# A change to a kernel

A Trainium2 kernel in raw Bass. Each change is traced through the code before it is run; then its result is given, and at the end why.

## The inputs

From the reference program:

~~~python
kernel_name = 'mk_macaron_d1_jaxref_r8_b28879'
_drawn_inputs = setup_inputs
def setup_inputs(seed: int=0):
    np.random.seed(seed)
    _w = jnp.asarray
    def _L0_attn_setup():
        import jax, jax.numpy as jnp
        import numpy as np
        D_MODEL = 256
        D_HEAD = 128
        N_HEADS = 16
        D_LATENT = 64
        B = 2
        S = 256
        key = jax.random.key(seed)
        ks = jax.random.split(key, 6)
        sc = 0.02
        return {'x': jax.random.normal(ks[0], (B, S, D_MODEL), jnp.float32), 'W_down': jax.random.normal(ks[1], (D_LATENT, D_MODEL), jnp.float32) * sc, 'W_uk': jax.random.normal(ks[2], (N_HEADS * D_HEAD, D_LATENT), jnp.float32) * sc, 'W_uv': jax.random.normal(ks[3], (N_HEADS * D_HEAD, D_LATENT), jnp.float32) * sc, 'W_q': jax.random.normal(ks[4], (N_HEADS * D_HEAD, D_MODEL), jnp.float32) * sc, 'W_o': jax.random.normal(ks[5], (D_MODEL, N_HEADS * D_HEAD), jnp.float32) * sc}
    _L0_attn_in = _L0_attn_setup()
    def _L0_ffn_setup():
        import jax, jax.numpy as jnp
        import numpy as np
        import math
        NUM_EXPERTS = 12
        TOP_K = 2
        CAP_FACTOR = 1.25
        key = jax.random.key(seed)
        k0, k1, k2, k3, k4 = jax.random.split(key, 5)
        B, S, H, F = (4, 512, 256, 32)
        hidden_states = jax.random.normal(k0, (B, S, H), jnp.float32)
        gate_w = jax.random.normal(k1, (NUM_EXPERTS, H), jnp.float32) * 0.02
        w1 = jax.random.normal(k2, (NUM_EXPERTS, F, H), jnp.float32) * 0.02
        w2 = jax.random.normal(k3, (NUM_EXPERTS, H, F), jnp.float32) * 0.02
        w3 = jax.random.normal(k4, (NUM_EXPERTS, F, H), jnp.float32) * 0.02
        return dict(hidden_states=hidden_states, gate_w=gate_w, w1=w1, w2=w2, w3=w3)
    _L0_ffn_in = _L0_ffn_setup()
    _d = {'L0_attn_x': _L0_attn_in['x'], 'L0_attn_W_down': _L0_attn_in['W_down'], 'L0_attn_W_uk': _L0_attn_in['W_uk'], 'L0_attn_W_uv': _L0_attn_in['W_uv'], 'L0_attn_W_q': _L0_attn_in['W_q'], 'L0_attn_W_o': _L0_attn_in['W_o'], 'L0_ffn_gate_w': _L0_ffn_in['gate_w'], 'L0_ffn_w1': _L0_ffn_in['w1'], 'L0_ffn_w2': _L0_ffn_in['w2'], 'L0_ffn_w3': _L0_ffn_in['w3']}
    _x0 = _d['L0_attn_x']
    _d['L0_attn_x'] = jax.random.normal(jax.random.fold_in(jax.random.key(seed), 1), (2, 512, 256), dtype=_x0.dtype)
    del _x0
    return _d
def setup_inputs(seed=0):
    import zlib
    import numpy as np
    out = dict(_drawn_inputs(seed))
    spreads = {}
    factors = {'L0_attn_W_down': 7.206,
     'L0_attn_W_uk': 8.0,
     'L0_attn_W_uv': 6.324,
     'L0_attn_W_q': 8.0,
     'L0_attn_W_o': 6.436,
     'L0_ffn_gate_w': 8.0,
     'L0_ffn_w1': 8.0,
     'L0_ffn_w2': 8.0,
     'L0_ffn_w3': 8.0}
    for name, (base, spread) in spreads.items():
        noise = np.random.default_rng([zlib.crc32(name.encode()), seed]).standard_normal(out[name].shape)
        drawn = base * np.exp(spread * noise) if base else spread * noise
        out[name] = jnp.asarray(drawn.astype(out[name].dtype))
    for name, factor in factors.items():
        out[name] = (out[name] * factor).astype(out[name].dtype)
    return out
~~~

## The kernel

This version passes the check below. Parts that the changes do not touch are left out, as marked.

~~~python
import concourse.bass as bass
from concourse import mybir
from contextlib import ExitStack
def bass_macaron_moe_mla_moe(
    nc: bass.Bass,
    x_in: bass.AP,
    W_down: bass.AP,
    W_uk: bass.AP,
    W_uv: bass.AP,
    W_q: bass.AP,
    W_o: bass.AP,
    gate_w: bass.AP,
    w1: bass.AP,
    w2: bass.AP,
    w3: bass.AP,
    out: bass.AP,
):
    F32 = mybir.dt.float32
    BF16 = mybir.dt.bfloat16
    FP16 = mybir.dt.float16
    I32 = mybir.dt.int32
    ALU = mybir.AluOpType
    ACT = mybir.ActivationFunctionType
    AX = mybir.AxisListType
    P = 128
    B, SEQ, D = x_in.shape
    T = B * SEQ
    NB = T // P
    SB = SEQ // P
    DC = D // P
    HALF = T // 2
    HB = HALF // P
    E, F, _ = w1.shape
    EF = E * F
    FC = EF // P
    EPC = P // F
    CAP = -(-T * 5 // (E * 4))
    LAT = W_down.shape[0]
    H = W_uk.shape[0] // P
    NP = H // 2
    SCALE = 1.0 / float(P) ** 0.5
    EPS = 1e-5
    HUGE = 1.5e38
    FAR = 3.4e38
    HEAD_UNITS = [[(0, 2, 0), (0, 0, 3 * P)], [(0, 3, 0)], [(0, 1, 0), (1, 1, 2 * P)],
                  [(1, 2, 0), (1, 0, 3 * P)], [(1, 3, 0)]]
    HU = len(HEAD_UNITS)
    UNITS = 2 * HU
    LAST_UNIT = [2, 4]
    SCORE_BANK = [0, 1, 7, 2, 0, 1, 2, 0, 1, 7]
    HELD_BY = [-3, -2, -1, -4, 0, 1, 3, 4, 5, None]
    Y_BANK = [0, 1, 2, 3, 4, 6, 0, 1]
    XT_BANK = [[6, 7], [4, 7]]
    M_BANK = [4, 5, 4, 5]
    N_BANK = [7, 6, 5, 3]
    LAT_BANK = [2, 1]
    FIRST_QUERY_BANK = [4, 0]
    OUT_BANK = [2, 0, 1, 7, 3, 2, 5, 4]
    x_d = x_in.rearrange("b s d -> (b s) d").rearrange("(n p) d -> p n d", p=P)
    out_d = out.rearrange("b s d -> (b s) d").rearrange("(n p) d -> p n d", p=P)
    ctx = ExitStack()
    with ctx:
        def sb(name, shape, dt):
            return ctx.enter_context(nc.sbuf_tensor(name, shape, dt))
        def sem(name):
            return ctx.enter_context(nc.semaphore(name))
        ident = sb("ident", [P, P], F32)
        identb = sb("identb", [P, P], BF16)
        tri = sb("tri", [P, P], BF16)
        onesb = sb("onesb", [P, P], BF16)
        maskneg = sb("maskneg", [P, SB * P], BF16)
        rank_i = sb("rank_i", [P, NB, E], I32)
        rank = sb("rank", [P, NB, E], F32)
        sel = sb("sel", [P, FC, P], BF16)
        X = sb("X", [P, NB, D], F32)
        xn = sb("xn", [P, NB, D], F32)
        xT = sb("xT", [P, DC, HALF], F32)
        xT_hi = sb("xT_hi", [P, DC, T], FP16)
        xT_lo = sb("xT_lo", [P, DC, T], FP16)
        st = sb("st", [P, NB, 6], F32)
        mv = sb("mv", [P, NB, 2], F32)
# ... lines 82 to 90 left out
        def within_cT(size, dt):
            at = taken[0]
            taken[0] += size * (2 if dt == F32 else 1)
            assert taken[0] <= NP * 2 * NB * P
            piece = cT_flat[:, at:taken[0]]
            return piece.bitcast(F32) if dt == F32 else piece
        hT_hi = within_cT(FC * T, BF16).rearrange("p (j t) -> p j t", j=FC)
        hT_lo = within_cT(FC * T, BF16).rearrange("p (j t) -> p j t", j=FC)
# ... lines 99 to 137 left out
        c_lo = ffn_buf[:, :, :].rearrange("p a n -> p (a n)").bitcast(BF16).rearrange("p (i n c) -> p i n c", i=NP, n=NB)
        Mq = [sb("Mq_hi", [P, DC, H, LAT], BF16), sb("Mq_lo", [P, DC, H, LAT], BF16)]
        Nv = [sb("Nv_hi", [P, NP, D], BF16), sb("Nv_lo", [P, NP, D], BF16)]
        latT_hi = sb("latT_hi", [P, T], BF16)
# ... lines 142 to 152 left out
        bank = [ctx.enter_context(nc.psum_tensor(f"bank{i}", [P, 512], F32)) for i in range(8)]
# ... lines 154 to 200 left out
        n_lo = sem("n_lo")
# ... lines 202 to 205 left out
        u_ps = sem("u_ps")
        u_taken = sem("u_taken")
        u_hi = sem("u_hi")
        u_lo = sem("u_lo")
# ... lines 210 to 212 left out
        prob_ready = sem("prob_ready")
# ... lines 214 to 224 left out
        cT_early = sem("cT_early")
# ... lines 226 to 231 left out
        def weight_splits():
            for n, wT in enumerate((w1T, w3T)):
                for c in range(DC):
                    yield bank[2 * n + c][:, 0:EF], [t[:, c, :] for t in wT]
            yield bank[4][:, 0:2 * D], [t[:, 0:2, :].rearrange("p j d -> p (j d)") for t in w2T]
            yield bank[5][:, 0:D], [t[:, 2, :] for t in w2T]
            src = bank[5][:, D:D + DC * LAT].rearrange("p (c l) -> p c l", c=DC)
            yield src.unsqueeze(2).to_broadcast([P, DC, 2, LAT]), [t[:, :, :, :] for t in wdT]
        N_W = 2 * DC + 3
        GATE_AT = D + DC * LAT
        def turned_lat(part):
            return bank[6][:, :].bitcast(BF16).rearrange("p (n r l) -> p n r l", n=NB, r=2)[:, :, part, :]
        def tokens(t):
            return slice(t * HALF, (t + 1) * HALF)
        def blk(n):
            return slice(n * P, (n + 1) * P)
        def beyond(i, j):
            return isinstance(i, int) and i * UNITS + j >= NP * UNITS
        @block.sync
        def _(sp):
# ... lines 252 to 267 left out
            def transpose_context(i, first, until, done):
                for part, c in enumerate((c_hi, c_lo)):
                    sp.dma_start_transpose(cT[:, i, part, first:until, :],
                                           c[:, i, first:until, :].rearrange("p n c -> p (n c)")).then_inc(done, 16)
            for i in range(NP):
                for t in range(2):
                    for part, ready in enumerate((u_hi, u_lo)):
                        sp.wait_ge(ready, i * 2 + (t + 1))
                        for side in range(2):
                            sp.dma_start(uc[LAT * part:LAT * (part + 1), i * 2 + side:i * 2 + side + 1, tokens(t)],
                                         stage[LAT * side:LAT * (side + 1), part:part + 1, tokens(t)]).then_inc(u_moved[t], 16)
                if i >= 2:
                    sp.wait_ge(clo_ready, B + 2 * B * (i - 1))
# ... lines 281 to 292 left out
        def _(pool):
# ... lines 294 to 318 left out
            def wo_low(c, part):
                pool.wait_ge(wo_hi, 2 * c + part // 2 + 1)
                cols = slice(part * (H * P // 4), (part + 1) * (H * P // 4))
                nc.gpsimd.tensor_tensor(wo_hl[1][:, c, cols], wo[:, c, cols], wo_hl[0][:, c, cols], ALU.subtract).then_inc(wo_lo, 1)
# ... lines 323 to 364 left out
            def divide_context(i, side):
                for b in range(B):
                    of_head = slice(LAT * side, LAT * (side + 1))
                    pool.wait_ge(rsum_ready, i * (2 * B) + (side * B + b + 1))
                    pool.wait_ge(ctx_free, i * (2 * B) + (side * B + B + b + 1))
                    nc.gpsimd.tensor_tensor(cst[:, b, :, :], craw[:, b, :, 0:LAT],
                                            rsum[:, b, :].unsqueeze(2).to_broadcast([P, SB, LAT]), ALU.mult).then_inc(cst_ready, 1)
                    pool.wait_ge(cst_ready, i * (2 * B) + (side * B + b + 1))
                    hi, lo = (c[:, bass.ds(i, 1), SB * b:SB * (b + 1), of_head].rearrange("p i n l -> p (i n) l") for c in (c_hi, c_lo))
                    nc.gpsimd.tensor_copy(hi, cst[:, b, :, :]).then_inc(chi_ready, 1)
                    pool.wait_ge(chi_ready, i * (2 * B) + (side * B + b + 1))
                    nc.gpsimd.tensor_tensor(lo, cst[:, b, :, :], hi, ALU.subtract).then_inc(clo_ready, 1)
            def split_second_queries(i):
                pool.wait_ge(u_moved[1], i * 64)
                pool.wait_ge(u_taken, i)
                nc.gpsimd.tensor_copy(stage[:, 0, tokens(1)], u_raw[:, :]).then_inc(u_hi, 1)
                pool.wait_ge(u_hi, i * 2 + 2)
                nc.gpsimd.tensor_tensor(stage[:, 1, tokens(1)], u_raw[:, :], stage[:, 0, tokens(1)], ALU.subtract).then_inc(u_lo, 1)
            for i in range(NP - 1):
                split_second_queries(i + 1)
# ... lines 385 to 389 left out
        def _(act):
            act.dma_start(X[:, HB // 2:HB, :], x_d[:, HB // 2:HB, :]).then_inc(ld["x0"], 16)
            act.dma_start(w1n[:, :, :], w1.rearrange("e f d -> (e f) d").rearrange("(j p) d -> p j d", p=P)).then_inc(ld["w1"], 16)
            act.dma_start(X[:, HB:NB, :], x_d[:, HB:NB, :]).then_inc(ld["x1"], 16)
            def layernorm_std(i, t):
                act.wait_ge(var_ready[i], t + 1)
                half = slice(t * HB, (t + 1) * HB)
                nc.scalar.activation(std[:, half], ve[:, half], ACT.Sqrt).then_inc(std_ready[i], 1)
            def wo_high(c, half):
                act.wait_ge(ld[f"wo{c}"], 16)
                cols = slice(half * (H * P // 2), (half + 1) * (H * P // 2))
                nc.scalar.copy(wo_hl[0][:, c, cols], wo[:, c, cols]).then_inc(wo_hi, 1)
            def split_xT(L, t):
                for c in range(DC):
                    act.wait_ge(xT_ps[2 * L], DC * t + c + 1)
                    nc.scalar.copy(xT_hi[:, c, tokens(t)], bank[XT_BANK[t][c]][:, :]).then_inc(xThi_ready[2 * L], 1)
                if t == 0:
                    for c in range(DC):
                        nc.scalar.copy(xT[:, c, :], bank[XT_BANK[0][c]][:, :]).then_inc(xT_32[L], 1)
            def ffn(L):
                def copy_h1(s):
                    act.wait_ge(h_ps[L], s + 1)
                    if s >= 2:
                        act.wait_ge(z_ready[L], s - 1)
                    nc.scalar.copy(h1c[:, s % 2, :], bank[2 * (s % 2)][:, :]).then_inc(h1_ready[L], 1)
                def silu(s):
                    t, j = divmod(s, FC)
                    act.wait_ge(z_ready[L], s + 1)
                    nc.scalar.activation(g[:, j, tokens(t)], g[:, j, tokens(t)], ACT.Silu).then_inc(silu_ready[L], 1)
                def split_h(s):
                    t, j = divmod(s, FC)
                    act.wait_ge(hw_ready[L], s + 1)
                    nc.scalar.copy(hT_hi[:, j, tokens(t)], g[:, j, tokens(t)]).then_inc(hThi_ready[L], 1)
                copy_h1(0)
                if L == 0:
# ... lines 425 to 429 left out
                if L == 0:
                    wo_high(0, 1)
                act.wait_ge(dlt_ready[L], 1)
                nc.scalar.activation(share[:, 0, :], dlt[:, :], ACT.Tanh, scale=-0.5)
                nc.scalar.activation(share[:, 1, :], dlt[:, :], ACT.Tanh, scale=0.5).then_inc(share_ready[L], 1)
# ... lines 435 to 453 left out
            for k, (src, dst) in enumerate(weight_splits()):
                act.wait_ge(w_ps, N_W if k >= N_W - 2 else k + 1)
                nc.scalar.copy(dst[0], src).then_inc(w_hi, 1)
                if k == 2 * DC - 1:
                    split_xT(0, 0)
                    layernorm_std(0, 1)
            ffn(0)
            act.wait_ge(ld["wuv"], 16)
            nc.scalar.copy(wuv_hl[0][:, :, :], wuv[:, :, :]).then_inc(wuv_hi, 1)
            layernorm_std(1, 0)
            def split_fold(k):
                act.wait_ge(m_ps, k + 1)
                hg, c = divmod(k, DC)
                nc.scalar.activation(Mq[0][:, c, 8 * hg:8 * hg + 8, :].rearrange("p h l -> p (h l)"), bank[M_BANK[k]][:, :],
                                     ACT.Copy, scale=SCALE).then_inc(m_hi, 1)
            def split_tokens(k):
                t, c = divmod(k, DC)
                act.wait_ge(xT_ps[1], k + 1)
                nc.scalar.copy(xT_hi[:, c, tokens(t)], bank[k][:, :]).then_inc(xThi_ready[1], 1)
            def split_W_q(half):
                heads = slice(H // 4 * half, H // 4 * (half + 1))
                nc.scalar.copy(wq_hl[0][:, heads, :], wq[:, H // 2:H, :][:, heads, :]).then_inc(wq_hi, 1)
            split_fold(0)
            layernorm_std(1, 1)
            nc.scalar.activation(warm[:, :], ident[:, 0:1], ACT.Exp)
            act.wait_ge(woT_ready, 16 * 2 * DC)
            act.wait_ge(ld["wq"], 16)
            split_fold(1)
            for k in range(DC):
                split_tokens(k)
            split_W_q(0)
            def split_N(k):
                act.wait_ge(n_ps, k + 1)
                nc.scalar.copy(Nv[0][:, 2 * k:2 * k + 2, :].rearrange("p h d -> p (h d)"), bank[N_BANK[k]][:, :]).then_inc(n_hi, 1)
            def take_queries(i):
                act.wait_ge(u_lo, i * 2)
                act.wait_ge(u_ps, i * 2 + 2)
                nc.scalar.copy(u_raw[:, :], bank[7][:, :]).then_inc(u_taken, 1)
            def split_queries(i, t):
                if not isinstance(i, int):
                    act.wait_ge(u_moved[t], i * 64)
                act.wait_ge(u_ps, i * 2 + (t + 1))
                nc.scalar.copy(stage[:, 0, tokens(t)], bank[FIRST_QUERY_BANK[t] if isinstance(i, int) and i == 0 else 7][:, :]).then_inc(u_hi, 1)
            def exponent(i, j):
                u = j % UNITS
                act.wait_ge(max_ready, i * UNITS + (j + 1))
                for n, (b, q, at) in enumerate(HEAD_UNITS[u % HU]):
                    cols = slice(at, at + P * (q + 1))
                    last = nc.scalar.activation(prob[:, u % 2, cols], bank[SCORE_BANK[u]][:, cols], ACT.Exp,
                                                bias=nmax[:, u, n:n + 1], scale=-1.0)
                last.then_inc(prob_ready, 1)
            def split(i, j):
                act.wait_ge(pT_ps, i * UNITS + (j + 1))
                nc.scalar.copy(pT_hi[:, j % 2, :], bank[3 + j % 2][:, :]).then_inc(pThi_ready, 1)
            def attention_step(i, j, queries=True):
                if not beyond(i, j + 3):
                    exponent(i, j + 3)
                if queries and j == 1:
                    split_queries(i + 1, 0)
                if queries and j == 3:
                    take_queries(i + 1)
                if not beyond(i, j + 2):
                    split(i, j + 2)
            def split_latents(t):
                act.wait_ge(lat_ps, t + 1)
                nc.scalar.copy(latT_hi[:, tokens(t)], bank[LAT_BANK[t]][:, :]).then_inc(lat_hi, 1)
            split_N(0)
            for k in range(DC, 2 * DC):
                split_tokens(k)
            split_N(1)
            split_W_q(1)
            act.wait_ge(ld["wuk"], 16)
            nc.scalar.copy(wuk_hl[0], wuk[:, H // 2:H, :]).then_inc(wq_hi, 1)
            split_N(2)
            split_queries(0, 0)
            split_latents(0)
            split_queries(0, 1)
            split_latents(1)
            split_N(3)
            split_fold(2)
            exponent(0, 0)
            exponent(0, 1)
            split_fold(3)
            split(0, 0)
            exponent(0, 2)
            split(0, 1)
            attention_step(0, 0)
            with act.Fori(0, NP - 1) as i:
                for j in range(1, UNITS + 1):
                    attention_step(i, j)
            for j in range(1, UNITS - 2):
                attention_step(NP - 1, j, queries=False)
            def split_last_context(b):
                act.wait_ge(ctx_free, (H - 1) * B + B + b + 1)
                nc.scalar.copy(c_hi[:, NP - 1, SB * b:SB * (b + 1), LAT:2 * LAT], cst[:, b, :, :]).then_inc(chi_last, 1)
            split_last_context(0)
            split_last_context(1)
            layernorm_std(2, 0)
            split_xT(1, 0)
            layernorm_std(2, 1)
            ffn(1)
        @block.vector
        def _(dve):
            steps = [0]
            def link(ins):
                steps[0] += 1
                ins.then_inc(dve_step, 1)
                dve.wait_ge(dve_step, steps[0])
            def variances(i, t):
                half = range(HB * t, HB * (t + 1))
                if i == 0:
                    dve.wait_ge(ld[f"x{t}"], 16 * (2 - t))
                for n in half:
                    nc.vector.bn_stats(st[:, n, :], X[:, n, :]).then_inc(st_ready, 1)
                aggregate(i, t)
            def statistics(k, n, waited):
                dve.wait_ge(x_added[k], waited)
                nc.vector.bn_stats(st[:, bass.ds(n, 1), :].rearrange("p a s -> p (a s)"),
                                   X[:, bass.ds(n, 1), :].rearrange("p a d -> p (a d)")).then_inc(st_ready, 1)
            def aggregate(i, t):
                half = range(HB * t, HB * (t + 1))
                dve.wait_ge(st_ready, NB * i + HB * (t + 1))
                for n in half:
                    last = nc.vector.bn_aggr(mv[:, n, :], st[:, n, :])
                link(last)
                nc.vector.tensor_scalar_add(ve[:, HB * t:HB * (t + 1)], mv[:, HB * t:HB * (t + 1), 1], EPS).then_inc(var_ready[i], 1)
            def normalise_tokens(i, t):
                dve.wait_ge(std_ready[i], t + 1)
                link(nc.vector.reciprocal(rstd[:, HB * t:HB * (t + 1)], std[:, HB * t:HB * (t + 1)]))
                for n in range(HB * t, HB * (t + 1)):
                    nc.vector.tensor_scalar(xn[:, n, :], X[:, n, :], mv[:, n, 0:1], rstd[:, n:n + 1],
                                            ALU.subtract, ALU.mult).then_inc(xn_ready[i], 1)
            def split_xT(L):
                for c in range(DC):
                    dve.wait_ge(xThi_ready[2 * L], DC + c + 1)
                    nc.vector.tensor_tensor(xT_lo[:, c, tokens(1)], bank[XT_BANK[1][c]][:, :], xT_hi[:, c, tokens(1)],
                                            ALU.subtract).then_inc(xTlo_ready[2 * L], 1)
            def split_weights(ks):
                for k, (src, dst) in enumerate(weight_splits()):
                    if k in ks:
                        dve.wait_ge(w_hi, N_W if k >= N_W - 2 else k + 1)
                        nc.vector.tensor_tensor(dst[1], src, dst[0], ALU.subtract).then_inc(w_lo, 1)
            def over_experts(v):
                return v.unsqueeze(2).to_broadcast([P, NB, E])
            def choose(L, src, k):
                link(nc.vector.reduce_max(top[:, k, :], src, AX.X))
                link(nc.vector.tensor_tensor(eq[:, :, :], src, over_experts(top[:, k, :]), ALU.is_equal))
                link(nc.vector.tensor_tensor(tb[:, :, :], eq[:, :, :], rank[:, :, :], ALU.mult))
                link(nc.vector.reduce_max(tr[:, k, :], tb[:, :, :], AX.X))
                nc.vector.tensor_tensor(chosen[:, k, :, :], tb[:, :, :], over_experts(tr[:, k, :]),
                                        ALU.is_equal).then_inc(chosen_ready[L], 1)
                dve.wait_ge(chosen_ready[L], k + 1)
            def ffn(L):
                def product(s):
                    t, j = divmod(s, FC)
                    dve.wait_ge(h1_ready[L], s + 1)
                    nc.vector.tensor_tensor(g[:, j, tokens(t)], h1c[:, s % 2, :], bank[2 * (s % 2) + 1][:, :],
                                            ALU.mult).then_inc(z_ready[L], 1)
                def weigh(s):
                    t, j = divmod(s, FC)
                    dve.wait_ge(wexp_ps[L], s + 1)
                    dve.wait_ge(silu_ready[L], s + 1)
                    nc.vector.tensor_tensor(g[:, j, tokens(t)], g[:, j, tokens(t)], bank[5 + 2 * (s % 2)][:, :],
                                            ALU.mult).then_inc(hw_ready[L], 1)
                def split_h(s):
                    t, j = divmod(s, FC)
                    dve.wait_ge(hThi_ready[L], s + 1)
                    nc.vector.tensor_tensor(hT_lo[:, j, tokens(t)], g[:, j, tokens(t)], hT_hi[:, j, tokens(t)],
                                            ALU.subtract).then_inc(hTlo_dve[L], 1)
                product(0)
# ... lines 624 to 686 left out
            def split_fold(k):
                dve.wait_ge(m_hi, k + 1)
                hg, c = divmod(k, DC)
                hi, lo = (m[:, c, 8 * hg:8 * hg + 8, :].rearrange("p h l -> p (h l)") for m in Mq)
                nc.vector.scalar_tensor_tensor(out=lo, in0=bank[M_BANK[k]][:, :], scalar=SCALE, in1=hi,
                                               op0=ALU.mult, op1=ALU.subtract).then_inc(m_lo, 1)
            def split_tokens(k):
                t, c = divmod(k, DC)
                dve.wait_ge(xThi_ready[1], k + 1)
                nc.vector.tensor_tensor(xT_lo[:, c, tokens(t)], bank[k][:, :], xT_hi[:, c, tokens(t)],
                                        ALU.subtract).then_inc(xTlo_ready[1], 1)
            for k in range(2):
# ... lines 699 to 701 left out
            def split_N(k):
                dve.wait_ge(n_hi, k + 1)
                hi, lo = (m[:, 2 * k:2 * k + 2, :].rearrange("p h d -> p (h d)") for m in Nv)
                nc.vector.tensor_tensor(lo, bank[N_BANK[k]][:, :], hi, ALU.subtract).then_inc(n_lo, 1)
            def split_queries(i, t):
                dve.wait_ge(u_hi, i * 2 + (t + 1))
                nc.vector.tensor_tensor(stage[:, 1, tokens(t)], bank[FIRST_QUERY_BANK[t] if isinstance(i, int) and i == 0 else 7][:, :], stage[:, 0, tokens(t)],
                                        ALU.subtract).then_inc(u_lo, 1)
            def row_max(i, j):
                u = j % UNITS
                dve.wait_ge(const_step, 2)
                dve.wait_ge(s_ps, i * UNITS + (j + 1))
                parts = HEAD_UNITS[u % HU]
                src = bank[SCORE_BANK[u]]
                for n, (b, q, at) in enumerate(parts):
                    last = nc.vector.tensor_tensor_reduce(
                        out=src[:, at:at + P * (q + 1)], in0=src[:, at:at + P * (q + 1)], in1=maskneg[:, SEQ - P * (q + 1):SEQ],
                        scale=-1.0, scalar=FAR, op0=ALU.add, op1=ALU.min, accum_out=nmax[:, u, n:n + 1])
                last.then_inc(max_ready, 1)
            def split(i, j):
                dve.wait_ge(pThi_ready, i * UNITS + (j + 1))
                nc.vector.tensor_tensor(pT_lo[:, j % 2, :], bank[3 + j % 2][:, :], pT_hi[:, j % 2, :],
                                        ALU.subtract).then_inc(pTlo_ready, 1)
            def take_context(i, side, b):
                src = bank[5 + b][:, 0:SB * (LAT + 1)].rearrange("p (q l) -> p q l", q=SB)
                dve.wait_ge(clo_ready, i * (2 * B) + (side * B + 1 + b))
                dve.wait_ge(ctx_ps, i * (2 * B) + (side * B + b + 1))
                nc.vector.tensor_copy(craw[:, b, :, :], src).then_inc(ctx_free, 1)
            def invert_sums(i, side):
                dve.wait_ge(ctx_free, i * (2 * B) + (side * B + 2 * B))
                nc.vector.reciprocal(rsum[:, :, :], craw[:, :, :, LAT]).then_inc(rsum_ready, B)
            def normalise_last(b):
                src = bank[5 + b][:, 0:SB * (LAT + 1)].rearrange("p (q l) -> p q l", q=SB)
                dve.wait_ge(clo_ready, (H - 1) * B + 1 + b)
                dve.wait_ge(ctx_ps, (H - 1) * B + b + 1)
                nc.vector.reciprocal(rsum[:, b, :], src[:, :, LAT]).then_inc(rsum_ready, 1)
                dve.wait_ge(rsum_ready, (H - 1) * B + b + 1)
                nc.vector.tensor_tensor(cst[:, b, :, :], src[:, :, 0:LAT],
                                        rsum[:, b, :].unsqueeze(2).to_broadcast([P, SB, LAT]), ALU.mult).then_inc(ctx_free, 1)
            def attention_step(i, j, queries=True):
                side, unit = divmod(j - 1, HU)
                if j and unit in LAST_UNIT:
                    take_context(i, side, LAST_UNIT.index(unit))
                if not beyond(i, j + 1):
                    split(i, j + 1)
                if not beyond(i, j + 4):
                    row_max(i, j + 4)
                if queries and j == 1:
                    split_queries(i + 1, 0)
                if j and unit == LAST_UNIT[-1]:
                    invert_sums(i, side)
            def split_latents(t):
                dve.wait_ge(lat_hi, t + 1)
                nc.vector.tensor_tensor(latT_lo[:, tokens(t)], bank[LAT_BANK[t]][:, :], latT_hi[:, tokens(t)],
                                        ALU.subtract).then_inc(lat_lo, 1)
            for k in range(2):
                split_N(k)
            split_queries(0, 0)
            split_N(2)
            split_latents(0)
            split_queries(0, 1)
            split_latents(1)
            split_N(3)
            split_fold(2)
            row_max(0, 0)
            row_max(0, 1)
            dve.wait_ge(lat_ps, 3)
            for part in range(2):
                last = nc.vector.tensor_copy(lat[:, :, part * (LAT + 1):part * (LAT + 1) + LAT], turned_lat(part))
            last.then_inc(lat_ready, 1)
            split_fold(3)
            row_max(0, 2)
            split(0, 0)
            row_max(0, 3)
            attention_step(0, 0)
            for i in range(NP - 1):
                for j in range(1, UNITS + 1):
                    attention_step(i, j)
            for j in range(1, UNITS - 2):
                attention_step(NP - 1, j, queries=False)
            def split_last_context(b):
                dve.wait_ge(chi_last, b + 1)
                hi, lo = (c[:, NP - 1, SB * b:SB * (b + 1), LAT:2 * LAT] for c in (c_hi, c_lo))
                nc.vector.tensor_tensor(lo, cst[:, b, :, :], hi, ALU.subtract).then_inc(clo_last, 1)
            def add_attention(n):
                dve.wait_ge(attn_ps, n + 1)
                nc.vector.tensor_tensor(X[:, n, :], X[:, n, :], bank[OUT_BANK[n]][:, 0:D], ALU.add).then_inc(x_added[1], 1)
            normalise_last(0)
            split(NP - 1, UNITS - 1)
            split_last_context(0)
            normalise_last(1)
            split_last_context(1)
            for n in range(NB):
                add_attention(n)
                statistics(1, n, n + 1)
# ... lines 797 to 805 left out
        def _(pe):
            mm = nc.tensor.matmul
            def split_product(dst, left, right, K, start=True, stop=True):
                terms = [(0, 0, k) for k in range(K)] + [(0, 1, k) for k in range(K)] + [(1, 0, k) for k in range(K)]
                for n, (a, b, k) in enumerate(terms):
                    last = mm(dst, left(k)[a], right(k)[b], start=start and n == 0, stop=stop and n == len(terms) - 1)
                return last
            def transpose_xn(i, t, banks):
                pe.wait_ge(xn_ready[i], HB * (t + 1))
                for c in range(DC):
                    for n in range(HB):
                        last = nc.tensor.transpose(bank[banks[c]][:, blk(n)], xn[:, HB * t + n, blk(c)], ident[:, :])
                    last.then_inc(xT_ps[i], 1)
# ... lines 819 to 833 left out
            def ffn(L):
                HIDDEN = [(0, n, w, k) for n in range(2) for w in range(2) for k in range(DC)]
                HI = len(HIDDEN)
                HIDDEN += [(1, n, 0, k) for n in range(2) for k in range(DC)]
                def hidden(s, first=0, until=len(HIDDEN)):
                    t, j = divmod(s, FC)
                    for m in range(first, until):
                        part, n, w, k = HIDDEN[m]
                        if m == 0:
                            pe.wait_ge(xThi_ready[2 * L], DC * (t + 1))
                            if s >= 2:
                                pe.wait_ge(z_ready[L], s - 1)
                        if L == 0 and s == 0 and m < HI and k == 0:
                            if (n, w) == (0, 0):
                                pe.wait_ge(w_lo, DC)
                            if n == 1:
                                pe.wait_ge((w_hi, w_lo)[w], 2 * DC)
                        if m == HI:
                            pe.wait_ge(xTlo_ready[2 * L], DC * (t + 1))
                        last = mm(bank[2 * (s % 2) + n][:, :], (w1T, w3T)[n][w][:, k, blk(j)],
                                  (xT_hi, xT_lo)[part][:, k, tokens(t)],
                                  start=(part == 0 and w == 0 and k == 0), stop=(part == 1 and k == DC - 1))
                    if until == len(HIDDEN):
                        last.then_inc(h_ps[L], 1)
                def spread(s):
                    t, j = divmod(s, FC)
                    if s >= 2:
                        pe.wait_ge(hw_ready[L], s - 1)
                    mm(bank[5 + 2 * (s % 2)][:, :], sel[:, j, :], wgtT[:, tokens(t)], start=True, stop=True).then_inc(wexp_ps[L], 1)
                def logits(n):
                    if n % HB == 0:
# ... lines 865 to 877 left out
                def second_half():
                    if L == 0:
                        pe.wait_ge(w_lo, 2 * DC + 1)
                    else:
                        pe.wait_ge(x_added[1], NB)
                    pe.wait_ge(xT_32[L], DC)
                    transpose_xn(2 * L, 1, XT_BANK[1])
                FIRST, SECOND = (slice(k * NB * E, (k + 1) * NB * E) for k in range(2))
                def rank_within(k, start, stop):
                    pe.wait_ge(chosen_ready[L], k + 1)
                    dst = bank[5][:, (FIRST, SECOND)[k]]
                    picks = chosen[:, k, :, :].rearrange("p n e -> p (n e)")
                    mm(dst, tri[:, :], picks, start=start, stop=False)
                    for n in range(1, NB):
                        last = mm(dst[:, n * E:NB * E], onesb[:, :], picks[:, 0:(NB - n) * E], start=False, stop=stop and n == NB - 1)
                    return last
                def positions_of_first():
                    pe.wait_ge(chosen_ready[L], 1)
                    blank = wgt_hl[:, 0:3, P // 2:P]
                    mm(bank[5][:, 0:2 * NB * E].rearrange("p (n c) -> p n c", n=3), tri[:, :], blank, start=True, stop=False)
                    rank_within(0, False, False)
                    for n in range(NB):
                        mm(bank[5][:, SECOND].rearrange("p (n e) -> p n e", n=NB), onesb[:, :],
                           chosen[:, 0, n, :].unsqueeze(1).to_broadcast([P, NB, E]), start=False, stop=False)
                def positions():
                    rank_within(1, False, True).then_inc(pos_ps[L], 1)
                def transpose_weights():
                    pe.wait_ge(wgt_ready[L], 1)
                    for n in range(NB):
                        last = nc.tensor.transpose(bank[6][:, :].bitcast(BF16)[:, blk(n)], wgt_hl[:, n, :], identb[:, :])
                    last.then_inc(wgtT_ps[L], 1)
# ... lines 909 to 933 left out
                for n in range(NB):
# ... lines 935 to 942 left out
                    for part, wparts in ((0, (0, 1)), (1, (0,))):
# ... lines 944 to 946 left out
                        for w in wparts:
                            for k in range(FC):
                                last = mm(bank[Y_BANK[n]][:, 0:D], (hT_hi, hT_lo)[part][:, k, blk(n)], w2T[w][:, k, :],
                                          start=(part == 0 and w == 0 and k == 0), stop=(part == 1 and k == FC - 1))
                    last.then_inc(y_ps[L], 1)
            pe.wait_ge(ones_ready, 1)
            for _ in range(12):
                mm(bank[7][:, :], onesb[:, :], onesb[:, :].unsqueeze(1).to_broadcast([P, 512 // P, P]), start=True, stop=True)
            pe.wait_ge(const_step, 2)
            for n, (wn, key) in enumerate(((w1n, "w1"), (w3n, "w3"))):
# ... lines 957 to 965 left out
            def fold_W_q(k):
                hg, c = divmod(k, DC)
                if hg == 0 and M_BANK[k] in Y_BANK:
                    pe.wait_ge(x_added[0], Y_BANK.index(M_BANK[k]) + 1)
                for h in range(8):
                    dst = bank[M_BANK[k]][:, LAT * h:LAT * (h + 1)]
                    if hg == 0:
                        last = mm(dst, wq[:, h, blk(c)], wuk[:, h, :], start=True, stop=True)
                    else:
                        last = split_product(dst, lambda _: [w[:, h, blk(c)] for w in wq_hl], lambda _: [w[:, h, :] for w in wuk_hl], 1)
                last.then_inc(m_ps, 1)
            for k in range(2):
                fold_W_q(k)
            pe.wait_ge(x_added[0], NB)
            def fold_W_o(k):
                for h in range(4):
                    side = h % 2
                    last = split_product(bank[N_BANK[k]][LAT * side:LAT * (side + 1), D * (h // 2):D * (h // 2 + 1)],
                                         lambda _: [w[:, 4 * k + h, :] for w in wuv_hl],
                                         lambda _: [w[:, 4 * k + h, :] for w in woT], 1)
                last.then_inc(n_ps, 1)
            def queries(i, t):
                first = isinstance(i, int) and i == 0
                if not first:
                    pe.wait_ge(u_lo, i * 2 + t)
                split_product(bank[FIRST_QUERY_BANK[t] if first else 7][:, :],
                              lambda k: [m[:, k, bass.ds(i * 2, 2), :].rearrange("p h l -> p (h l)") for m in Mq],
                              lambda k: [xT_hi[:, k, tokens(t)], xT_lo[:, k, tokens(t)]], DC).then_inc(u_ps, 1)
            def scores(i, j):
                u = j % UNITS
                first_use = {0: 0, 2: 1}
                if u in first_use:
                    pe.wait_ge(u_moved[first_use[u]], i * 64 + 64 * (j // UNITS + 1))
                if HELD_BY[u] is None:
                    if not (isinstance(i, int) and i == NP - 1):
                        pe.wait_ge(u_taken, i + 1)
                else:
                    held = HELD_BY[u] + j - u
                    if not (isinstance(i, int) and i * UNITS + held < 0):
                        pe.wait_ge(prob_ready, i * UNITS + (held + 1))
                dst = bank[SCORE_BANK[u]]
                for n, (b, q, at) in enumerate(HEAD_UNITS[u % HU]):
                    cols = slice(at, at + P * (q + 1))
                    keys = slice(SEQ * b, SEQ * b + P * (q + 1))
                    queries_of = uc[:, i * 2 + j // HU, SEQ * b + P * q:SEQ * b + P * (q + 1)]
                    mm(dst[:, cols], queries_of, latT_hi[:, keys], start=True, stop=False)
                    last = mm(dst[:, cols], queries_of, latT_lo[:, keys], start=False, stop=True)
                last.then_inc(s_ps, 1)
            def transposes(i, j):
                pe.wait_ge(prob_ready, i * UNITS + (j + 1))
                if not (isinstance(i, int) and i == 0 and j < 2):
                    pe.wait_ge(pTlo_ready, i * UNITS + (j - 1))
                for k in range(SB):
                    last = nc.tensor.transpose(bank[3 + j % 2][:, blk(k)], prob[:, j % 2, blk(k)], ident[:, :])
                last.then_inc(pT_ps, 1)
            def context(i, j):
                unit = j % HU
                if unit == 0 or unit == 2:
                    pe.wait_ge(ctx_free, i * (2 * B) + (j // HU * B + unit // 2 + 1))
                pe.wait_ge(pTlo_ready, i * UNITS + (j + 1))
                for b, q, at in HEAD_UNITS[unit]:
                    dst = bank[5 + b][:, q * (LAT + 1):(q + 1) * (LAT + 1)]
                    for k in range(q + 1):
                        n = SB * b + k
                        p_hi, p_lo = (p[:, j % 2, at + P * k:at + P * (k + 1)] for p in (pT_hi, pT_lo))
                        mm(dst, p_hi, lat[:, n, 0:LAT + 1], start=(k == 0), stop=False)
                        mm(dst[:, 0:LAT], p_hi, lat[:, n, LAT + 1:2 * LAT + 1], start=False, stop=False)
                        last = mm(dst, p_lo, lat[:, n, 0:LAT + 1], start=False, stop=(k == q))
                if unit in LAST_UNIT:
                    last.then_inc(ctx_ps, 1)
            def attention_step(i, j, with_queries=True):
                if with_queries and j in (1, 3):
                    queries(i + 1, j // 2)
                if not beyond(i, j + 4):
                    scores(i, j + 4)
                context(i, j)
                if not beyond(i, j + 2):
                    transposes(i, j + 2)
            pe.wait_ge(wuv_lo, 1)
            pe.wait_ge(woT_ready, 16 * 2 * DC)
            def latents(t):
                split_product(bank[LAT_BANK[t]][:, :],
                              lambda k: [w[:, k, :, :].rearrange("p r l -> p (r l)") for w in wdT],
                              lambda k: [xT_hi[:, k, tokens(t)], xT_lo[:, k, tokens(t)]], DC).then_inc(lat_ps, 1)
            fold_W_o(0)
            transpose_xn(1, 0, [0, 1])
            fold_W_o(1)
            transpose_xn(1, 1, [2, 3])
            pe.wait_ge(m_lo, 2)
            fold_W_o(2)
            pe.wait_ge(xTlo_ready[1], DC)
            queries(0, 0)
            pe.wait_ge(xTlo_ready[1], 2 * DC)
            latents(0)
            queries(0, 1)
            latents(1)
            fold_W_o(3)
            pe.wait_ge(wq_lo, 1)
            pe.wait_ge(u_lo, 1)
            fold_W_q(2)
            pe.wait_ge(n_lo, 2)
            pe.wait_ge(lat_lo, 2)
            for n in range(NB):
                for part, latT in enumerate((latT_hi, latT_lo)):
                    last = nc.tensor.transpose(turned_lat(part)[:, n, :], latT[0:LAT, blk(n)], identb[0:LAT, 0:LAT])
            last.then_inc(lat_ps, 1)
            pe.wait_ge(u_lo, 2)
            for j in range(2):
                scores(0, j)
            pe.wait_ge(n_lo, 3)
            fold_W_q(3)
            pe.wait_ge(n_lo, 4)
            transposes(0, 0)
            scores(0, 2)
            pe.wait_ge(m_lo, 3)
            transposes(0, 1)
            scores(0, 3)
            pe.wait_ge(lat_ready, 1)
            pe.wait_ge(m_lo, 4)
            attention_step(0, 0)
            with pe.Fori(0, NP - 1) as i:
                for j in range(1, UNITS + 1):
                    attention_step(i, j)
            TERMS = [(0, 0), (0, 1), (1, 0)]
            def project(n, first, until):
                for i in range(first, until):
                    for part, w in TERMS:
                        last = mm(bank[OUT_BANK[n]][:, 0:D], cT[:, i, part, n, :], Nv[w][:, i, :],
                                  start=(i == 0 and (part, w) == TERMS[0]), stop=(i == NP - 1 and (part, w) == TERMS[-1]))
                if until == NP:
                    last.then_inc(attn_ps, 1)
            ahead = {UNITS - 4: (0, 2), UNITS - 3: (2, 3), UNITS - 2: (3, 4), UNITS - 1: (4, NP - 2)}
            for j in range(1, UNITS):
                if j == min(ahead):
                    pe.wait_ge(cT_early, 16 * 2 * (NP - 2))
                if j in ahead:
                    project(0, *ahead[j])
                attention_step(NP - 1, j, with_queries=False)
            for n in range(1, HB):
                project(n, 0, NP - 2)
            pe.wait_ge(cT_mid, 16 * 2)
            pe.wait_ge(cT_last[0], 16 * 2)
            for n in range(HB):
                project(n, NP - 2, NP)
            pe.wait_ge(cT_last[1], 16 * 2)
            for n in range(HB, NB):
                if n == NB - 1:
                    transpose_xn(2, 0, XT_BANK[0])
                if n == HB + 1:
                    pe.wait_ge(x_added[1], 1)
                project(n, 0, NP)
            pe.wait_ge(x_added[1], NB - 1)
            ffn(1)
_INS = ['L0_attn_x', 'L0_attn_W_down', 'L0_attn_W_uk', 'L0_attn_W_uv', 'L0_attn_W_q', 'L0_attn_W_o',
        'L0_ffn_gate_w', 'L0_ffn_w1', 'L0_ffn_w2', 'L0_ffn_w3']
_OUTS = [((2, 512, 256), 'float32')]
def kernel(**inputs):
    import numpy as _np
    import concourse.bacc as _bacc
    from concourse import mybir as _mybir
    from concourse.bass_utils import run_bass_kernel_spmd as _run
    nc = _bacc.Bacc("TRN2", target_bir_lowering=False, num_devices=1)
    arrays, args = {}, []
    for name in _INS:
        a = _np.ascontiguousarray(inputs[name])
        arrays[f"in_{name}_dram"] = a
        args.append(nc.dram_tensor(f"in_{name}_dram", a.shape, _mybir.dt.from_np(a.dtype), kind="ExternalInput").ap())
    for i, (shape, dtype) in enumerate(_OUTS):
        dt = _mybir.dt.from_np(_np.dtype(dtype))
        args.append(nc.dram_tensor(f"out_{i}_dram", shape, dt, kind="ExternalOutput").ap())
# ... lines 1136 to 1140 left out
~~~

## The check

Each version is built for the chip and then run in the instruction-level simulator with its race detector on. The run must end, and the outputs must be finite and agree with the reference within bounds. A version can fail by a data race, a semaphore race, a deadlock, NaN or inf, wrong values, a read of memory that it has not written, or a refusal by the build. The simulator fills memory that was never written with NaN and refuses most reads of bytes that still belong to an earlier tile. The race detector takes semaphore waits and drains, with what follows from them, as order. Queue order serves between TensorE's matmuls and transposes, except in the row-tile case below; on another engine it does not order a compute instruction's write after an earlier compute instruction's read, whatever the distance. It also counts as data races, when nothing orders them, two engines on one PSUM bank and 32-partition quadrant, reads included; two matmuls from different row tiles of one tiling mode into one bank and quadrant; and two Pool instructions in which different Q7 cores both read or both write the same 16 partitions, the cores being counted from each operand's start partition. A wait on an engine's compute instruction covers its earlier compute instructions. Most reads of SBUF or PSUM bytes last written under another tensor's name are refused, padding included.

## Change 1, to the kernel above

~~~diff
--- before.py
+++ after.py
@@ -47,15 +47,16 @@
     HU = len(HEAD_UNITS)
     UNITS = 2 * HU
     LAST_UNIT = [2, 4]
-    SCORE_BANK = [0, 1, 7, 2, 0, 1, 2, 0, 1, 7]
-    HELD_BY = [-3, -2, -1, -4, 0, 1, 3, 4, 5, None]
+    SCORE_BANK = [0, 1, 2, 0, 1, 2, 0, 1, 2, 7]
+    HELD_BY = [-4, -3, -2, 0, 1, 2, 3, 4, 5, None]
+    QUERY_STEPS = [[7, 8, 9], [1, 2, 3]]
     Y_BANK = [0, 1, 2, 3, 4, 6, 0, 1]
     XT_BANK = [[6, 7], [4, 7]]
     M_BANK = [4, 5, 4, 5]
     N_BANK = [7, 6, 5, 3]
     LAT_BANK = [2, 1]
     FIRST_QUERY_BANK = [4, 0]
-    OUT_BANK = [2, 0, 1, 7, 3, 2, 5, 4]
+    OUT_BANK = [0, 1, 2, 7, 3, 0, 5, 4]
     x_d = x_in.rearrange("b s d -> (b s) d").rearrange("(n p) d -> p n d", p=P)
     out_d = out.rearrange("b s d -> (b s) d").rearrange("(n p) d -> p n d", p=P)
     ctx = ExitStack()
@@ -490,7 +491,7 @@
                 act.wait_ge(u_ps, i * 2 + 2)
                 nc.scalar.copy(u_raw[:, :], bank[7][:, :]).then_inc(u_taken, 1)
             def split_queries(i, t):
-                if not isinstance(i, int):
+                if not (isinstance(i, int) and i == 0):
                     act.wait_ge(u_moved[t], i * 64)
                 act.wait_ge(u_ps, i * 2 + (t + 1))
                 nc.scalar.copy(stage[:, 0, tokens(t)], bank[FIRST_QUERY_BANK[t] if isinstance(i, int) and i == 0 else 7][:, :]).then_inc(u_hi, 1)
@@ -505,12 +506,12 @@
             def split(i, j):
                 act.wait_ge(pT_ps, i * UNITS + (j + 1))
                 nc.scalar.copy(pT_hi[:, j % 2, :], bank[3 + j % 2][:, :]).then_inc(pThi_ready, 1)
-            def attention_step(i, j, queries=True):
+            def attention_step(i, j, queries=True, following=True):
                 if not beyond(i, j + 3):
                     exponent(i, j + 3)
-                if queries and j == 1:
-                    split_queries(i + 1, 0)
-                if queries and j == 3:
+                if following and j == QUERY_STEPS[0][-1]:
+                    split_queries(i + 2, 0)
+                if queries and j == QUERY_STEPS[1][-1]:
                     take_queries(i + 1)
                 if not beyond(i, j + 2):
                     split(i, j + 2)
@@ -537,12 +538,15 @@
             split(0, 0)
             exponent(0, 2)
             split(0, 1)
+            split_queries(1, 0)
             attention_step(0, 0)
-            with act.Fori(0, NP - 1) as i:
+            with act.Fori(0, NP - 2) as i:
                 for j in range(1, UNITS + 1):
                     attention_step(i, j)
+            for j in range(1, UNITS + 1):
+                attention_step(NP - 2, j, following=False)
             for j in range(1, UNITS - 2):
-                attention_step(NP - 1, j, queries=False)
+                attention_step(NP - 1, j, queries=False, following=False)
             def split_last_context(b):
                 act.wait_ge(ctx_free, (H - 1) * B + B + b + 1)
                 nc.scalar.copy(c_hi[:, NP - 1, SB * b:SB * (b + 1), LAT:2 * LAT], cst[:, b, :, :]).then_inc(chi_last, 1)
@@ -738,7 +742,7 @@
                 dve.wait_ge(rsum_ready, (H - 1) * B + b + 1)
                 nc.vector.tensor_tensor(cst[:, b, :, :], src[:, :, 0:LAT],
                                         rsum[:, b, :].unsqueeze(2).to_broadcast([P, SB, LAT]), ALU.mult).then_inc(ctx_free, 1)
-            def attention_step(i, j, queries=True):
+            def attention_step(i, j, queries=True, following=True):
                 side, unit = divmod(j - 1, HU)
                 if j and unit in LAST_UNIT:
                     take_context(i, side, LAST_UNIT.index(unit))
@@ -746,8 +750,8 @@
                     split(i, j + 1)
                 if not beyond(i, j + 4):
                     row_max(i, j + 4)
-                if queries and j == 1:
-                    split_queries(i + 1, 0)
+                if following and j == QUERY_STEPS[0][-1]:
+                    split_queries(i + 2, 0)
                 if j and unit == LAST_UNIT[-1]:
                     invert_sums(i, side)
             def split_latents(t):
@@ -773,12 +777,13 @@
             row_max(0, 2)
             split(0, 0)
             row_max(0, 3)
+            split_queries(1, 0)
             attention_step(0, 0)
             for i in range(NP - 1):
                 for j in range(1, UNITS + 1):
-                    attention_step(i, j)
+                    attention_step(i, j, following=i + 2 < NP)
             for j in range(1, UNITS - 2):
-                attention_step(NP - 1, j, queries=False)
+                attention_step(NP - 1, j, queries=False, following=False)
             def split_last_context(b):
                 dve.wait_ge(chi_last, b + 1)
                 hi, lo = (c[:, NP - 1, SB * b:SB * (b + 1), LAT:2 * LAT] for c in (c_hi, c_lo))
@@ -987,10 +992,21 @@
             def queries(i, t):
                 first = isinstance(i, int) and i == 0
                 if not first:
-                    pe.wait_ge(u_lo, i * 2 + t)
+                    pe.wait_ge(n_lo, 4)
                 split_product(bank[FIRST_QUERY_BANK[t] if first else 7][:, :],
                               lambda k: [m[:, k, bass.ds(i * 2, 2), :].rearrange("p h l -> p (h l)") for m in Mq],
                               lambda k: [xT_hi[:, k, tokens(t)], xT_lo[:, k, tokens(t)]], DC).then_inc(u_ps, 1)
+            def query_piece(i, t, piece):
+                if t:
+                    pe.wait_ge(u_lo, i * 2 + 1)
+                elif piece == 0:
+                    pe.wait_ge(prob_ready, (i - 1) * UNITS)
+                m, x = ((0, 0), (0, 1), (1, 0))[piece]
+                for k in range(DC):
+                    last = mm(bank[7][:, :], Mq[m][:, k, bass.ds(i * 2, 2), :].rearrange("p h l -> p (h l)"),
+                              (xT_hi, xT_lo)[x][:, k, tokens(t)], start=(piece == 0 and k == 0), stop=(piece == 2 and k == DC - 1))
+                if piece == 2:
+                    last.then_inc(u_ps, 1)
             def scores(i, j):
                 u = j % UNITS
                 first_use = {0: 0, 2: 1}
@@ -1033,11 +1049,13 @@
                         last = mm(dst, p_lo, lat[:, n, 0:LAT + 1], start=False, stop=(k == q))
                 if unit in LAST_UNIT:
                     last.then_inc(ctx_ps, 1)
-            def attention_step(i, j, with_queries=True):
-                if with_queries and j in (1, 3):
-                    queries(i + 1, j // 2)
+            def attention_step(i, j, with_queries=True, following=True):
                 if not beyond(i, j + 4):
                     scores(i, j + 4)
+                if following and j in QUERY_STEPS[0]:
+                    query_piece(i + 2, 0, QUERY_STEPS[0].index(j))
+                if with_queries and j in QUERY_STEPS[1]:
+                    query_piece(i + 1, 1, QUERY_STEPS[1].index(j))
                 context(i, j)
                 if not beyond(i, j + 2):
                     transposes(i, j + 2)
@@ -1082,10 +1100,13 @@
             scores(0, 3)
             pe.wait_ge(lat_ready, 1)
             pe.wait_ge(m_lo, 4)
+            queries(1, 0)
             attention_step(0, 0)
-            with pe.Fori(0, NP - 1) as i:
+            with pe.Fori(0, NP - 2) as i:
                 for j in range(1, UNITS + 1):
                     attention_step(i, j)
+            for j in range(1, UNITS + 1):
+                attention_step(NP - 2, j, following=False)
             TERMS = [(0, 0), (0, 1), (1, 0)]
             def project(n, first, until):
                 for i in range(first, until):
@@ -1100,7 +1121,7 @@
                     pe.wait_ge(cT_early, 16 * 2 * (NP - 2))
                 if j in ahead:
                     project(0, *ahead[j])
-                attention_step(NP - 1, j, with_queries=False)
+                attention_step(NP - 1, j, with_queries=False, following=False)
             for n in range(1, HB):
                 project(n, 0, NP - 2)
             pe.wait_ge(cT_mid, 16 * 2)
~~~

### Trace

1. Diff inventory, in order.
- Constants: `SCORE_BANK`, `HELD_BY`, `OUT_BANK` change, and `QUERY_STEPS` is new. These touch PSUM banks 0, 1, 2, 7 and `prob_ready`.
- ScalarE `split_queries`: the `u_moved` wait now applies to every i except integer 0.
- ScalarE steps: `split_queries(i + 2, 0)` at j=9, `take_queries(i + 1)` at j=3, an early `split_queries(1, 0)`, Fori shortened to NP-2, and NP-2 unrolled.
- VectorE: the same move of `split_queries`, with `following=i + 2 < NP`.
- TensorE: `queries` waits `n_lo` 4; `query_piece` is new on bank 7; pieces run at steps 7, 8, 9 and 1, 2, 3; `queries(1, 0)` comes before step 0; loop peeled.

2. Score banks. H=16, NP=8, UNITS=10. Bank 0 serves units 0, 3, 6; bank 1 serves 1, 4, 7; bank 2 serves 2, 5, 8; bank 7 serves 9. Earlier users: unit 0 follows unit 6 of the last trip (-4), 1 follows 7 (-3), 2 follows 8 (-2), 3 to 8 follow 0 to 5. `HELD_BY` equals this list. `prob_ready` follows `max_ready`, so it covers VectorE's in-place rewrite and ScalarE's read.

3. First scores. `scores(0, 2)` moves to bank 2, last holding `latents(0)`; TensorE waited `lat_lo` 2. `scores(0, 3)` moves to bank 0 and waits `prob_ready` 1. Can that stall? `exponent(0, 0)` needs `row_max(0, 0)`, which needs `s_ps` 1 from an earlier score. TensorE has also issued the fold for `split_fold(2)`. The already printed `transposes(0, 0)` needs the same exponent, so no cycle forms. `scores(0, 4)` waits for 2 and `scores(0, 5)` for 3; exponents 0 to 2 precede ScalarE's step 0.

4. `queries(1, 0)` writes bank 7. Bank 7 last held `N_BANK[0]`, and `n_lo` 4 covers both of its readers. Its operands Mq heads 2 and 3 come from folds 0 and 1, covered by `m_lo`; xT_hi and xT_lo by `xTlo_ready` 4. It raises `u_ps` to 3. ScalarE waits `u_moved[0]` 64, then `u_ps` 3, and writes stage, making `u_hi` 3; VectorE makes `u_lo` 3. Before this, VectorE needs `row_max(0, 3)`, whose score was already issued; ScalarE needs transpose 1, also issued. Nothing waits backwards.

5. Pieces for t=1 at step (i,1). `pe.wait_ge(u_lo, i * 2 + 1)` with argument i+1 gives 2i+3. For i=0 that is 3, the VectorE subtraction of (1,0), so both bank 7 readers are done. The middle trip i=3 asks for 9, given at step (2,9). The last, i=6, asks for 15, from `split_queries(7, 0)` at step (5,9). `u_ps` becomes 2i+4, and `take_queries(i + 1)` waits `(i+1)*2+2`, the same number.

6. Is an accumulation broken between pieces? Steps 1, 2, 3 issue scores 5, 6, 7 on banks 2, 0, 1. Steps 7, 8, 9 issue scores 11, 12, 13 on banks 1, 2, 0. Contexts use 5 and 6, transposes 3 and 4. The Trainium skill's PSUM page says a starting matmul clears bits only in its own bank, so bank 7 keeps its partial sum. The three (m, x) pairs match `split_product`'s terms, with start on the first and stop on the last.

7. Unit 9 on bank 7. It is issued at step (i,5) after `u_taken` i+1, so ScalarE's copy is over; Pool reads only `u_raw`. The t=0 piece 0 at step (i,7) waits `prob_ready` `(i+2-1)*10`, which is exponent (i,9). ScalarE reaches that at its step 6, with the score issued at TensorE step 5. For i=7 no wait is coded, but `transposes(6, 9)` had waited for the previous exponent on bank 7, and `queries` for 8 do not exist.

8. Could `u_hi` or `u_lo` be met by the wrong producer? ScalarE's (i+2,0) must follow Pool's (i+1,1). TensorE at step (i,8) issues score 12, unit 2, waiting `u_moved[1]` 64(i+2); those DMAs waited Pool's `u_hi` and `u_lo`. `u_ps` 2(i+2)+1 comes at step 9, after that wait. ScalarE waits for it. For i=0: Pool's fourth increment, DMA total 128, TensorE, ScalarE's fifth. The order is total. Pool's wait for `u_hi` 2i+4 likewise follows the third by way of `u_taken`.

9. Stage reuse. ScalarE waits `u_moved[0]` `(i+2)*64`, so both DMAs' parts of i+1 have been read before it overwrites part 0; VectorE follows through `u_hi`. `u_raw`: `take_queries(i+1)` waits `u_lo` 2(i+1), the Pool subtraction of trip i; the extra early (i+1,0) increment comes later in the fixed order, so it cannot stand in. uc is indexed per pair, thus early DMAs land in unused heads.

10. Deadlock at step (i,9). TensorE: score 13 waits an exponent issued at ScalarE step 7, then piece 2 with no wait for t=0. ScalarE: exponent 12, then `split_queries`, both fed. VectorE: `split(i, 10)` is fed by ScalarE step 8, score 13 by TensorE step 9. `context(i, 9)` needs VectorE step 8. Sync may lag by its `clo_ready` wait: iteration 2 moves its queries, then asks for 6, the context (0, side 1), well before trip 1's step 9 can stop anything. `u_moved[0]` for i+2 is first wanted at step (i+1,6), when sync at iteration i+1 needs `clo_ready` 4i+2, the context of (i-1, side 1). It closes. Some sync lines after that wait are left out and unchanged.

11. Loop ends. Fori runs i=0..5, so i+2 reaches 7 and `bass.ds(14, 2)` fits. The unrolled i=6 has `following=False` and still runs `take_queries(7)`; score (6,9) waits `u_taken` 7. VectorE's condition also stops at i=5. `u_ps` totals match: 2+1+7+6=16. Inside the Fori, `(i - 1)` is formed on an expression; ordinary integer arithmetic is expected of it.

12. `OUT_BANK`. `project(0)` starts at j=6 on bank 0; unit 6's exponent was waited for by `transposes(7, 6)` at step 4, and no later score uses bank 0. Banks 1, 2, 7 had units 7, 8, 9, waited at steps 5, 6, 7; their projections come after step 9. `project(5)` reuses bank 0 after `x_added[1]` 1, the reader of `project(0)`. Banks 3, 5, 4, 7 keep their old places. `ffn(1)` starts after `x_added[1]` 7, so banks 0 to 3 are drained.

13. nmax per unit: `row_max(i, u)` follows a score whose queue earlier waited for the same unit's exponent of the trip before. New operands are bf16 Mq with fp16 xT, the same pair as `split_product`.

14. Weighing: no fault found. The riskiest access is `query_piece` piece 0 into bank 7 over unit 9's scores, closed by `pe.wait_ge(prob_ready, (i - 1) * UNITS)`; the next riskiest is the `u_hi` order, closed by the unit 2 `u_moved[1]` wait at step 8. The forecast is a pass, with remaining doubt on omitted sync and Pool lines.

Verdict before the run: it passes the check (chance of passing: 87 in 100).

### Result

The version passed the check.

## Why change 1 passed

A near version failed with a data race:

~~~text
PsumBankConflict: PSUM bank conflict (core 0): PE WRITE(bank2) and the earlier DVE WRITE(bank2) both use PSUM bank 2, partitions 0-31, and nothing orders them: the earlier instruction is DVE instruction #507 and engine PE is only synchronized with DVE instructions through #504.
[cut]
~~~

From that version to this one:

~~~diff
--- before.py
+++ after.py
@@ -57,5 +57,5 @@
     LAT_BANK = [2, 1]
     FIRST_QUERY_BANK = [4, 0]
-    OUT_BANK = [2, 0, 1, 7, 3, 2, 5, 4]
+    OUT_BANK = [0, 1, 2, 7, 3, 0, 5, 4]
     x_d = x_in.rearrange("b s d -> (b s) d").rearrange("(n p) d -> p n d", p=P)
     out_d = out.rearrange("b s d -> (b s) d").rearrange("(n p) d -> p n d", p=P)
~~~

The easiest place to break is the output projection that starts inside the last trip. `project(0, ...)` first runs at j = 6, before that step's attention work, and clears and writes bank `OUT_BANK[0]`.

By then TensorE has issued every score, and `transposes(7, 7)` at step 5 has made it wait only for unit 7's exponent. Unit 8's exponent is waited for by `transposes(7, 8)`, later in step 6. Score (7, 9) brings no wait in the last trip.

The bank chosen must therefore have finished with its scores by unit 7. The new `SCORE_BANK` puts units 2, 5 and 8 on bank 2, and units 0, 3 and 6 on bank 0. `OUT_BANK = [0, 1, 2, 7, 3, 0, 5, 4]` starts on bank 0, whose last exponent was waited for at step 4.

The near version kept `[2, 0, 1, 7, 3, 2, 5, 4]`. Its message has a TensorE write of bank 2 after VectorE #507, with TensorE ordered only through #504; likely #507 belongs to `row_max(7, 8)`. In the earlier kernel bank 2 ended with unit 6, so the old list was safe.

The rule on two engines in one bank and quadrant comes from the check, the message and the Trainium skill's PSUM page.

On a chip. No chip run of this version is shown, and a pass in the simulator leaves that open.

The trace in hindsight. The forecast was right. Step 12 decided it: it placed unit 6 last on bank 0, its wait at step 4, and units 7, 8 and 9 at steps 5, 6 and 7, with the other projections after step 9.

One detail of step 9 is false: `u_lo` 2(i+1) is called "the Pool subtraction of trip i". For i = 0 the value 2 is VectorE's `split_queries(0, 1)`, because Pool starts with `split_second_queries(1)`. The order still holds.

Step 10 rested partly on sync lines that are left out, and step 11 on an expectation about `(i - 1)` over a loop expression. The pass settles both for the simulator. The final weighing named bank 7 as the riskiest access, while the near version failed on bank 2.

To carry over. When score units are reassigned to PSUM banks, recheck each later user that starts before the last units are consumed: find the last unit on its bank and the wait that TensorE has already passed for that unit's readers.
